# A change to a kernel

A Trainium2 kernel in Tile for eight cores. Each change is traced through the code before it is run; then its result is given, and at the end why.

## The inputs

From the reference program:

~~~python
kernel_name = 'mk_conv_preact_d2_conv_nhwc32_4b165c'
def setup_float32(seed: int = 0):
    np.random.seed(seed)
    _w = jnp.asarray
    def _rec_inputs():
        import jax
        import jax.numpy as jnp
        _gk = jax.random.key(0)
        x = -0.0002928 + 1 * jax.random.normal(jax.random.fold_in(_gk, 1), (16, 256, 32, 32), jnp.float32)
        return x
    x = _rec_inputs()
    def _L0_conv_setup():
        import jax, jax.numpy as jnp
        import numpy as np
        B, C, W, H = (16, 256, 32, 32)
        HEADS = 4
        key = jax.random.key(0)
        ks = jax.random.split(key, 9)
        d = C // HEADS
        return {'x': jax.random.normal(ks[0], (B, C, W, H), jnp.float32), 'Wq': jax.random.normal(ks[1], (C, C), jnp.float32) * 0.05, 'bq': jax.random.normal(ks[2], (C,), jnp.float32) * 0.05, 'Wk': jax.random.normal(ks[3], (C, C), jnp.float32) * 0.05, 'bk': jax.random.normal(ks[4], (C,), jnp.float32) * 0.05, 'Wv': jax.random.normal(ks[5], (C, C), jnp.float32) * 0.05, 'bv': jax.random.normal(ks[6], (C,), jnp.float32) * 0.05, 'rel_h': jax.random.normal(ks[7], (1, HEADS, d, 1, H), jnp.float32), 'rel_w': jax.random.normal(ks[8], (1, HEADS, d, W, 1), jnp.float32)}
    _L0_conv_all = _L0_conv_setup()
    _L0_conv_in = {k: v for k, v in _L0_conv_all.items() if k in ('Wq', 'bq', 'Wk', 'bk', 'Wv', 'bv', 'rel_h', 'rel_w', )}
    del _L0_conv_all
    def _L1_conv_setup():
        import jax, jax.numpy as jnp
        import numpy as np
        B, C, W, H = (16, 256, 32, 32)
        HEADS = 4
        key = jax.random.key(0)
        ks = jax.random.split(key, 9)
        d = C // HEADS
        return {'x': jax.random.normal(ks[0], (B, C, W, H), jnp.float32), 'Wq': jax.random.normal(ks[1], (C, C), jnp.float32) * 0.05, 'bq': jax.random.normal(ks[2], (C,), jnp.float32) * 0.05, 'Wk': jax.random.normal(ks[3], (C, C), jnp.float32) * 0.05, 'bk': jax.random.normal(ks[4], (C,), jnp.float32) * 0.05, 'Wv': jax.random.normal(ks[5], (C, C), jnp.float32) * 0.05, 'bv': jax.random.normal(ks[6], (C,), jnp.float32) * 0.05, 'rel_h': jax.random.normal(ks[7], (1, HEADS, d, 1, H), jnp.float32), 'rel_w': jax.random.normal(ks[8], (1, HEADS, d, W, 1), jnp.float32)}
    _L1_conv_all = _L1_conv_setup()
    _L1_conv_in = {k: v for k, v in _L1_conv_all.items() if k in ('Wq', 'bq', 'Wk', 'bk', 'Wv', 'bv', 'rel_h', 'rel_w', )}
    del _L1_conv_all
    return {
        "x": x,
        "L0_conv_Wq": _L0_conv_in["Wq"],
        "L0_conv_bq": _L0_conv_in["bq"],
        "L0_conv_Wk": _L0_conv_in["Wk"],
        "L0_conv_bk": _L0_conv_in["bk"],
        "L0_conv_Wv": _L0_conv_in["Wv"],
        "L0_conv_bv": _L0_conv_in["bv"],
        "L0_conv_rel_h": _L0_conv_in["rel_h"],
        "L0_conv_rel_w": _L0_conv_in["rel_w"],
        "L1_conv_Wq": _L1_conv_in["Wq"],
        "L1_conv_bq": _L1_conv_in["bq"],
        "L1_conv_Wk": _L1_conv_in["Wk"],
        "L1_conv_bk": _L1_conv_in["bk"],
        "L1_conv_Wv": _L1_conv_in["Wv"],
        "L1_conv_bv": _L1_conv_in["bv"],
        "L1_conv_rel_h": _L1_conv_in["rel_h"],
        "L1_conv_rel_w": _L1_conv_in["rel_w"],
    }
def setup_inputs():
    return {k: jnp.asarray(v).astype(jnp.bfloat16) for k, v in setup_float32(0).items()}
~~~

## The kernel

This version passes the check below.

~~~python
import concourse.bass as bass
import concourse.tile as tile
from concourse import mybir
from concourse.libnrt import PhysicalAddress, get_dma_mask_from_physical, logical_to_physical_core_id
BF = mybir.dt.bfloat16
F32 = mybir.dt.float32
I32 = mybir.dt.int32
ALU = mybir.AluOpType
AF = mybir.ActivationFunctionType
AX = mybir.AxisListType
ET = mybir.EngineType
NB = 2
HEADS, D = 4, 64
N = 1024
CT = 2
GROUPS = 16
PARTS = ((0, 512), (512, 256), (768, 256))
N_ARMS = 256
EPS = 1e-5
RECIP_LO, RECIP_HI = 1e-34, 1e25
WV_NORM = 100.0
CHECKS = 16 * 8 + 4
LNAMES = ("L0_conv_", "L1_conv_")
def input_shard_spec():
    return {"x": (("core_a", "core_b", "hbm"), None, None, None)}
class Net:
    def __init__(self, tc, ins, outs, fast, tag):
        self.tc, self.nc, self.ins, self.outs = tc, tc.nc, ins, outs
        self.fast, self.tag = fast, tag
        self.xh, self.vt, self.x1, self.zt, self.pt, self.ot, self.av = {}, {}, {}, {}, {}, {}, {}
        self.outt, self.ab, self.sq, self.gtmp = {}, {}, {}, {}
    def pools(self, stack):
        tc, t = self.tc, self.tag
        e = stack.enter_context
        self.const = e(tc.tile_pool(name=t + "const", bufs=1))
        self.work = e(tc.tile_pool(name=t + "work", bufs=2))
        PS = bass.MemoryType.PSUM
        self.ps_s = e(tc.tile_pool(name=t + "pss", bufs=2, space=PS))
        self.ps_av = e(tc.tile_pool(name=t + "psav", bufs=2, space=PS))
        self.ps_m = e(tc.tile_pool(name=t + "psm", bufs=2, space=PS))
    def load(self):
        nc, ins, cp = self.nc, self.ins, self.const
        self.x = [cp.tile([128, CT, N], BF, name=f"x{b}") for b in range(NB)]
        xin = ins["x"].rearrange("b (k p) w h -> b p k (w h)", p=128)
        nc.sync.dma_start(out=self.x[0][:, 0, :], in_=xin[0, :, 0, :])
        nc.scalar.dma_start(out=self.x[0][:, 1, 0:512], in_=xin[0, :, 1, 0:512])
        nc.sync.dma_start(out=self.x[0][:, 1, 512:N], in_=xin[0, :, 1, 512:N])
        nc.scalar.preload_act_table_set("natural_log_exp_and_others")
        self.wn = {(l, w): cp.tile([128, CT, 256], BF, name=f"wn{l}{w}") for l in range(2) for w in "qkv"}
        self.bqk16 = cp.tile([128, 2, HEADS], BF, name="bqk16")
        self.bv16 = cp.tile([128, 2, CT], BF, name="bv16")
        self.b0 = cp.tile([96, 2, D], BF, name="b0")
        self.rh = cp.tile([64, 2, HEADS, 32], BF, name="rh")
        self.rw = cp.tile([64, 2, HEADS, 32], BF, name="rw")
        def weight(l, w, q):
            q.dma_start(out=self.wn[l, w][:], in_=ins[LNAMES[l] + "W" + w].rearrange("(k p) c -> p k c", p=128))
        def rels(l, q):
            q.dma_start(out=self.rh[:, l], in_=ins[LNAMES[l] + "rel_h"].rearrange("a e d b h -> d (a e) (b h)"))
            q.dma_start(out=self.rw[:, l], in_=ins[LNAMES[l] + "rel_w"].rearrange("a e d w b -> d (a e) (w b)"))
        def biases(l, q):
            L = LNAMES[l]
            with nc.allow_non_contiguous_dma(reason="bias columns"):
                q.dma_start(out=self.bqk16[0:64, l], in_=ins[L + "bq"].rearrange("(e d) -> d e", d=D))
                q.dma_start(out=self.bqk16[64:128, l], in_=ins[L + "bk"].rearrange("(e d) -> d e", d=D))
                q.dma_start(out=self.bv16[:, l], in_=ins[L + "bv"].rearrange("(k p) -> p k", p=128))
        weight(0, "q", nc.sync)
        weight(0, "k", nc.sync)
        weight(0, "v", nc.sync)
        rels(0, nc.sync)
        for i, w in enumerate("qk"):
            nc.sync.dma_start(out=self.b0[64:96, i], in_=ins[LNAMES[0] + "b" + w][0:D].unsqueeze(0).to_broadcast([32, D]))
        nc.sync.dma_start(out=self.x[1][:], in_=xin[1])
        for l in range(2):
            biases(l, nc.sync)
        rels(1, nc.sync)
        for w in "qkv":
            weight(1, w, nc.sync)
        self.busy = cp.tile([128, 512], BF, name="busy")
        self.ident = cp.tile([128, 128], BF, name="ident")
        self.ones = cp.tile([128, 128], F32, name="ones")
        self.ones16 = cp.tile([128, 128], BF, name="ones16")
        self.eps = cp.tile([128, 1], F32, name="eps")
        self.zero = cp.tile([128, GROUPS], F32, name="zero")
        self.half = cp.tile([128, GROUPS], F32, name="half")
        nc.gpsimd.memset(self.half[:], -0.5)
        nc.vector.memset(self.busy[:], 0.0)
        nc.vector.memset(self.ident[:], 0.0)
        nc.gpsimd.affine_select(out=self.ident[:], in_=self.ident[:], compare_op=ALU.not_equal, fill=1.0,
                                base=0, pattern=[[-1, 128]], channel_multiplier=1)
        nc.vector.memset(self.ones16[:], 1.0)
        nc.vector.memset(self.ones[:], 1.0)
        nc.vector.memset(self.eps[:], EPS)
        nc.vector.memset(self.zero[:], 0.0)
        self.bqk = [cp.tile([128, HEADS], F32, name=f"bqk{l}") for l in range(2)]
        self.bv = [cp.tile([128, CT], F32, name=f"bv{l}") for l in range(2)]
        self.R = cp.tile([128, CHECKS], F32, name="recips")
        self.wz = [cp.tile([128, CT, HEADS, 128], BF, name=f"wz{l}") for l in range(2)]
        self.wv = [cp.tile([128, CT, 256], BF, name=f"wv{l}") for l in range(2)]
        self.y = [[cp.tile([128, 32, 32], BF, name=f"y{l}{h}") for h in range(HEADS)] for l in range(2)]
        self.st = {}
    def bias_casts(self, l):
        nc = self.nc
        nc.gpsimd.tensor_copy(self.bqk[l][:], self.bqk16[:, l])
        nc.gpsimd.tensor_copy(self.bv[l][:], self.bv16[:, l])
    def first_head(self):
        nc, cp, wk, x = self.nc, self.const, self.work, self.x[0]
        self.onehot = cp.tile([96, 32], BF, name="onehot")
        oneg = cp.tile([128, GROUPS], F32, name="oneg")
        gmean = cp.tile([128, 4, GROUPS, 2], F32, name="gmean")
        eye32 = cp.tile([32, 32], F32, name="eye32")
        with nc.allow_low_precision("one-hot"):
            nc.vector.tensor_reduce(self.onehot[:], self.ident[0:96].rearrange("p (a h) -> p h a", a=4), axis=AX.X,
                                    op=ALU.add)
        nc.vector.tensor_reduce(oneg[:], self.ident[:].rearrange("p (a g t) -> p g a t", a=4, t=2), axis=AX.XY,
                                op=ALU.add)
        nc.vector.tensor_scalar(gmean[:], oneg[:].unsqueeze(1).unsqueeze(3).to_broadcast([128, 4, GROUPS, 2]),
                                1.0 / (2 * 32 * 256), None, op0=ALU.mult)
        nc.vector.tensor_copy(eye32[:], self.ident[0:32, 0:32])
        hot = cp.tile([64, 4, 32], BF, name="hot")
        nc.vector.tensor_copy(hot[:], self.onehot[0:64].unsqueeze(1).to_broadcast([64, 4, 32]))
        sums = self.ps_av.tile([128, 2, 32], F32, name="tsums", tag="av")
        s = wk.tile([128, 2], F32, name="tsum", tag="tsum")
        def add_up(i, src, k, cs=range(8)):
            for c in cs:
                nc.tensor.matmul(sums[:, i], src[:, c * 128:(c + 1) * 128], self.ones16[:, 0:32],
                                 start=i == 0 and k == 0 and c == 0, stop=k == CT - 1 and c == 7,
                                 skip_group_check=True)
        sq = [wk.tile([128, N], BF, name=f"sqb{k}", tag=f"sqb{k}", bufs=1) for k in range(CT)]
        for c in (slice(0, 512), slice(512, 768)):
            nc.scalar.activation(sq[0][:, c], x[:, 0, c], AF.Square)
        for k, c in ((0, slice(768, N)), (1, slice(0, 512)), (1, slice(512, N))):
            nc.vector.tensor_tensor(sq[k][:, c], x[:, k, c], x[:, k, c], op=ALU.mult)
        early = self.ps_av.tile([128, 512], F32, name="early", tag="av")
        def warm(ps, *widths):
            for n in widths:
                nc.tensor.matmul(ps[:, 0:n], self.busy[:, 0:128], self.busy[:, 0:n], start=True, stop=True)
        warm(early, 512, 512, 512, 512, 256)
        add_up(0, x[:, 0], 0)
        warm(early, 512)
        add_up(0, x[:, 1], 1, range(4))
        add_up(1, sq[0], 0, (6, 7, 0, 1, 2, 3))
        add_up(0, x[:, 1], 1, range(4, 8))
        add_up(1, sq[1], 1, range(4))
        add_up(1, sq[0], 0, (4, 5))
        add_up(1, sq[1], 1, range(4, 8))
        nc.vector.tensor_copy(s[:], sums[:, :, 0])
        self.wtrans(0, "q", "s", (0,))
        self.wtrans(0, "k", "v", (0,))
        cps = self.ps_av.tile([128, 2], F32, name="cps", tag="av")
        nc.tensor.matmul(cps[:], gmean[:].rearrange("p a g t -> p (a g t)"), s[:], start=True, stop=True)
        (vevac,) = self.wtrans(0, "v", "s", (0,), True)
        wsp = self.ps_av.tile([64, 128], F32, name="wsp", tag="av")
        for k in range(CT):
            nc.tensor.matmul(wsp[:], self.ones16[:, 0:64], self.wz[0][:, k, 0, :], start=k == 0, stop=k == CT - 1)
        ztile = [self.ps_s.tile([128, 512], F32, name=f"zps0{hf}", tag="s") for hf in range(2)]
        zps = [ztile[hf][:] for hf in range(2)]
        wvt = self.ps_m.tile([64, 128], F32, name="wvt", tag="m")
        wvp = wvt[:]
        for hf in range(2):
            c = slice(hf * 512, hf * 512 + 512)
            for k in range(CT):
                nc.tensor.matmul(zps[hf], self.wz[0][:, k, 0, :], x[:, k, c], start=k == 0, stop=False)
        co = wk.tile([128, 8], F32, name="co", tag="co")
        nc.scalar.activation(co[:, 1:2], cps[:, 0:1], AF.Square)
        nc.vector.scalar_tensor_tensor(co[:, 2:3], cps[:, 1:2], co[:, 1:2], self.zero[:, 0:1], op0=ALU.subtract,
                                       op1=ALU.max)
        vevac()
        nmean = wk.tile([128, 1], F32, name="nmean", tag="nmean")
        nc.vector.tensor_scalar(nmean[:], cps[:, 0:1], -1.0, None, op0=ALU.mult)
        wsb = wk.tile([64, 128], F32, name="wsb", tag="wsb")
        fold = wk.tile([96, 128], BF, name="fold", tag="fold")
        nc.vector.tensor_scalar(wsb[:], wsp[:], nmean[0:64], None, op0=ALU.mult)
        nc.vector.tensor_copy(fold[0:64], wsb[:])
        for k in range(CT):
            nc.tensor.matmul(wvp, self.ones16[:, 0:64], self.wv[0][:, k, 0:128], start=k == 0, stop=k == CT - 1)
        vps = [self.ps_av.tile([128, 4, 128], F32, name=f"vps0{q}", tag="av") for q in range(2)]
        def raw_v(*js):
            for j in js:
                for k in range(CT):
                    nc.tensor.matmul(vps[j // 4][:, j % 4], x[:, k, j * 128:(j + 1) * 128], self.wv[0][:, k, 0:128],
                                     start=j % 4 == 0 and k == 0, stop=False, skip_group_check=True)
        raw_v(0)
        nc.vector.tensor_tensor(fold[32:64], wsb[32:64], fold[32:64], op=ALU.subtract)
        nc.scalar.activation(co[:, 3:4], co[:, 2:3], AF.Ln, bias=self.eps[:])
        nc.scalar.activation(co[:, 5:6], co[:, 3:4], AF.Exp, scale=-0.5)
        nc.scalar.activation(co[:, 4:5], co[:, 3:4], AF.Exp, scale=0.5)
        diag = wk.tile([32, 2, 32], F32, name="diag", tag="diag")
        nc.scalar.activation(diag[:, 0], eye32[:], AF.Copy, scale=co[0:32, 5:6])
        nc.scalar.activation(fold[64:96], self.b0[64:96].rearrange("p a d -> p (a d)"), AF.Copy, scale=co[64:96, 4:5])
        foldv = wk.tile([64, 128], BF, name="foldv", tag="foldv")
        nc.scalar.activation(foldv[:], wvp, AF.Copy, scale=nmean[0:64])
        nc.vector.tensor_tensor(co[:, 6:7], nmean[:], co[:, 5:6], op=ALU.mult)
        ab = [cp.tile([128, 32], F32, name=f"ab0{i}") for i in range(2)]
        rps = [self.ps_m.tile([128, 32], F32, name=f"rps{i}", tag="m")[:] for i in range(2)]
        nc.tensor.matmul(rps[0], self.ones[0:32], diag[:, 0], start=True, stop=True)
        nc.scalar.copy(ab[0][:], rps[0])
        nc.scalar.activation(diag[:, 1], eye32[:], AF.Copy, scale=co[0:32, 6:7])
        self.zt[0] = wk.tile([128, N], BF, name="z", tag="z", bufs=3)
        z = self.zt[0]
        yf = self.y[0][0][64:128].rearrange("p w h -> p (w h)")
        v3 = "p (w h) -> p w h"
        for hf in range(2):
            nc.tensor.matmul(zps[hf], fold[:], self.onehot[:].unsqueeze(1).to_broadcast([96, 16, 32]), start=False,
                             stop=True)
        nc.vector.scalar_tensor_tensor(foldv[32:64], wvp[32:64], nmean[32:64], foldv[32:64], op0=ALU.mult,
                                       op1=ALU.subtract)
        raw_v(1, 2)
        nc.tensor.matmul(rps[1], self.ones[0:32], diag[:, 1], start=True, stop=True)
        raw_v(3, 4, 5)
        def fold_v(q):
            nc.tensor.matmul(vps[q][:], hot[:].rearrange("p a h -> p (a h)"), foldv[:].unsqueeze(1).to_broadcast([64, 4, 128]), start=False, stop=True,
                             skip_group_check=True)
        for hf in range(2):
            c = slice(hf * 512, hf * 512 + 512)
            nc.vector.tensor_tensor(z[:, c].rearrange(v3, h=32), zps[hf].rearrange(v3, h=32),
                                    ab[0][:].unsqueeze(1).to_broadcast([128, 16, 32]), op=ALU.mult)
            if hf == 0:
                nc.scalar.copy(ab[1][:], rps[1])
            (nc.scalar.copy if hf == 0 else nc.vector.tensor_copy)(yf[:, c], z[0:64, c])
        self.more_v = [lambda: raw_v(6, 7), lambda: fold_v(0), lambda: fold_v(1)]
        self.first_v = [lambda q=q: nc.vector.tensor_scalar(
            self.vt[0][:, 4 * q:4 * q + 4, 0:2, 0:D], vps[q][:].rearrange("p j (e d) -> p j e d", d=D), co[:, 5:6], None,
            op0=ALU.mult) for q in range(2)]
        self.ab[0] = [ab[i][:].unsqueeze(1) for i in range(2)]
    def rel(self, l, h):
        shp = [64, 32, 32]
        self.nc.gpsimd.tensor_tensor(
            self.y[l][h][0:64], self.rh[:, l, h, :].unsqueeze(1).to_broadcast(shp),
            self.rw[:, l, h, :].unsqueeze(2).to_broadcast(shp), op=ALU.add)
    def wtrans(self, l, w, eng, kos=(0, 1), later=False):
        nc = self.nc
        evacs = []
        cp = nc.vector.tensor_copy if eng == "v" else nc.scalar.copy
        for ko in kos:
            ps = self.ps_m.tile([128, CT, 128], BF, name="wps", tag="m")
            for kc in range(CT):
                nc.tensor.transpose(ps[:, kc, :], self.wn[l, w][:, ko, kc * 128:(kc + 1) * 128], self.ident[:])
            if w == "v":
                dst, src = self.wv[l][:, :, ko * 128:(ko + 1) * 128], ps[:]
            else:
                o = 0 if w == "q" else 64
                dst, src = self.wz[l][:, :, 2 * ko:2 * ko + 2, o:o + 64], ps[:].rearrange("c k (e d) -> c k e d", d=D)
            evacs.append(lambda dst=dst, src=src: cp(dst, src))
            if not later:
                evacs.pop()()
        return evacs
    def gn_src(self, b, l):
        return self.x[b] if l == 0 else self.x1[b]
    def gn_square(self, b, l, k):
        x = self.gn_src(b, l)[:, k, :]
        sq = self.sq[b, k] = self.work.tile([128, N], F32, name="sq", tag="sq")
        self.nc.gpsimd.tensor_tensor(sq[:], x, x, op=ALU.mult)
    def gn_sums(self, b, l, k):
        nc, wk = self.nc, self.work
        x = self.gn_src(b, l)[:, k, :]
        if k == 0:
            self.st[b] = wk.tile([128, CT, 2, GROUPS], F32, name="st", tag="st")
        nc.vector.tensor_reduce(self.st[b][:, k, 0], x.rearrange("p (w g t) -> p g w t", g=GROUPS, t=2), axis=AX.XY,
                                op=ALU.add)
    def gn_squares(self, b, k):
        self.nc.vector.tensor_reduce(self.st[b][:, k, 1],
                                     self.sq[b, k][:].rearrange("p (w g t) -> p g w t", g=GROUPS, t=2), axis=AX.XY,
                                     op=ALU.add)
    def gn_both(self, b):
        pool, st = self.nc.gpsimd, self.st[b]
        both = self.work.tile([128, 2, GROUPS], F32, name="gboth", tag="gboth")
        self.both = [self.work.tile([128, 2, GROUPS], BF, name=f"gpair{i}", tag=f"gpair{i}") for i in range(2)]
        pool.tensor_tensor(both[:], st[:, 0], st[:, 1], op=ALU.add)
        pool.tensor_copy(self.both[0][:], both[:])
        pool.tensor_tensor(self.both[1][:], both[:], self.both[0][:], op=ALU.subtract)
    def gn_coef(self, b):
        nc, wk, st = self.nc, self.work, self.st[b]
        both = self.both
        ps = self.ps_m.tile([128, 2, GROUPS], F32, name="gnps", tag="m")
        for i in range(2):
            nc.tensor.matmul(ps[:], self.ones16[:], both[i][:], start=i == 0, stop=i == 1)
        m = wk.tile([128, 2, GROUPS], F32, name="gm", tag="gm")
        v = wk.tile([128, GROUPS], F32, name="gv", tag="gv")
        ab = wk.tile([128, 2, GROUPS], F32, name="gab", tag="gab")
        nc.vector.tensor_scalar(m[:], ps[:], 1.0 / (2 * 32 * 256), None, op0=ALU.mult)
        nc.vector.tensor_tensor(v[:], m[:, 0], m[:, 0], op=ALU.mult)
        nc.vector.tensor_tensor(v[:], m[:, 1], v[:], op=ALU.subtract)
        nc.vector.tensor_scalar(v[:], v[:], 0.0, EPS, op0=ALU.max, op1=ALU.add)
        self.gn = m, v, ab
    def gn_coef2(self, b):
        nc = self.nc
        m, v, ab = self.gn
        nc.gpsimd.tensor_tensor(ab[:, 0], v[:], self.half[:], op=ALU.pow)
        nc.gpsimd.tensor_tensor(ab[:, 1], m[:, 0], ab[:, 0], op=ALU.mult)
        nc.gpsimd.tensor_tensor(ab[:, 1], self.zero[:], ab[:, 1], op=ALU.subtract)
        self.ab[b] = [ab[:, i].unsqueeze(1).unsqueeze(3) for i in range(2)]
    def gn_apply(self, b, l, hf, parts=((0, 0), (0, 1), (1, 0), (1, 1)), sub=slice(0, 512)):
        nc, wk = self.nc, self.work
        x = self.gn_src(b, l)
        if hf == 0 and parts[0] == (0, 0) and sub.start == 0:
            self.xh[b] = wk.tile([128, CT, N], BF, name="xh", tag="xh", bufs=2)
        xh = self.xh[b]
        a, o = self.ab[b]
        if len(a.shape) == 4:
            view, shp = (lambda t: t.rearrange("p (w g t) -> p w g t", g=GROUPS, t=2)), [128, (sub.stop - sub.start) // 32, GROUPS, 2]
        else:
            view, shp = (lambda t: t.rearrange("p (w h) -> p w h", h=32)), [128, (sub.stop - sub.start) // 32, 32]
        c = slice(hf * 512 + sub.start, hf * 512 + sub.stop)
        for k, add in parts:
            e1 = nc.gpsimd if k else nc.vector
            if add:
                e1.tensor_tensor(view(xh[:, k, c]), view(self.gtmp[k][:, sub]), o.to_broadcast(shp), op=ALU.add)
            else:
                self.gtmp[k] = wk.tile([128, 512], F32, name="gtmp", tag=f"gtmp{k}", bufs=2)
                e1.tensor_tensor(view(self.gtmp[k][:, sub]), view(x[:, k, c]), a.to_broadcast(shp), op=ALU.mult)
    def projz(self, t, width=512):
        nc = self.nc
        b, l, h = self.unit(t)
        tiles = {}
        def step(half, c, k):
            if c == 0 and k == 0:
                if half == 0:
                    self.zt[t] = self.work.tile([128, N], BF, name="z", tag="z", bufs=3)
                tiles[half] = self.ps_m.tile([128, 512], F32, name="zps", tag="m")
            z, ps = self.zt[t], tiles[half]
            nc.tensor.matmul(ps[:, c:c + width], self.wz[l][:, k, h, :],
                             self.xh[b][:, k, half * 512 + c:half * 512 + c + width], start=k == 0, stop=k == CT - 1)
            if c + width == 512 and k == CT - 1:
                cols = slice(half * 512, half * 512 + 512)
                nc.vector.tensor_scalar(z[:, cols], ps[:], self.bqk[l][:, h:h + 1], None, op0=ALU.add)
                yf = self.y[l][h][64:128].rearrange("p w h -> p (w h)")
                nc.vector.tensor_copy(yf[:, cols], z[0:64, cols])
        return [lambda a=(half, c, k): step(*a) for half in range(2) for c in range(0, 512, width) for k in range(CT)]
    def value_tile(self, b):
        v = self.vt[b] = self.work.tile([128, 8, HEADS, D + 1], BF, name="vt", tag="vt", bufs=2)
        self.nc.gpsimd.memset(v[:, :, :, D:D + 1], 1.0)
    def projv(self, b, l):
        nc = self.nc
        tiles = {}
        def step(j):
            jp, i = j // 2, j % 2
            if j == 0:
                self.value_tile(b)
            if i == 0:
                tiles[jp] = self.ps_m.tile([128, 2, HEADS, D], F32, name="vps", tag="m")
            ps = tiles[jp]
            for k in range(CT):
                nc.tensor.matmul(ps[:, i].rearrange("p e d -> p (e d)"), self.xh[b][:, k, j * 128:(j + 1) * 128],
                                 self.wv[l][:, k, :], start=k == 0, stop=k == CT - 1)
            if i == 1:
                nc.vector.tensor_copy(self.vt[b][:, 2 * jp:2 * jp + 2, :, 0:D], ps[:])
        return [lambda j=j: step(j) for j in range(8)]
    def projv_pair(self, b, l, e0):
        nc = self.nc
        tiles = {}
        def step(j):
            q, i = j // 4, j % 4
            if i == 0:
                tiles[q] = self.ps_m.tile([128, 4, 2, D], F32, name="vps", tag="m")
            ps = tiles[q]
            for k in range(CT):
                nc.tensor.matmul(ps[:, i].rearrange("p e d -> p (e d)"), self.xh[b][:, k, j * 128:(j + 1) * 128],
                                 self.wv[l][:, k, e0 * D:e0 * D + 128], start=k == 0, stop=k == CT - 1)
            if i == 3:
                nc.vector.tensor_copy(self.vt[b][:, 4 * q:4 * q + 4, e0:e0 + 2, 0:D], ps[:])
        return [lambda j=j: step(j) for j in range(8)]
    def unit(self, t):
        b, l = ((0, 0), (1, 0), (0, 1), (1, 1))[t // 4]
        return b, l, t % 4
    def score(self, t, j):
        nc = self.nc
        b, l, h = self.unit(t)
        if j == 0:
            self.pt[t] = self.work.tile([128, 8, N], BF, name="pt", tag="pt", bufs=3)
        ps = self.ps_s.tile([128, N], F32, name="sps", tag="s")
        yf = self.y[l][h][:].rearrange("p w h -> p (w h)")
        for i in range(2):
            c = slice(i * 512, i * 512 + 512)
            nc.tensor.matmul(ps[:, c], self.zt[t][:, j * 128:(j + 1) * 128], yf[:, c], start=True, stop=True)
        nc.scalar.activation(self.pt[t][:, j], ps[:], AF.Exp)
    def score_last(self, t, s):
        nc = self.nc
        b, l, h = self.unit(t)
        if s == 0:
            self.pt[t] = self.work.tile([128, 8, N], BF, name="pt", tag="pt", bufs=3)
        part = (0, 0, 0, 0, 1, 1, 2, 2)[s]
        c0, w = PARTS[part]
        blocks = N // w
        j0 = (s - (0, 4, 6)[part]) * blocks
        ps = self.ps_s.tile([128, blocks, w], F32, name="sps", tag="s")
        q = self.y[l][h][:].rearrange("p w h -> p (w h)")[:, c0:c0 + w]
        for i in range(blocks):
            nc.tensor.matmul(ps[:, i], self.zt[t][:, (j0 + i) * 128:(j0 + i + 1) * 128], q, start=True, stop=True)
        step = blocks // 2 if s == 7 else blocks
        for i in range(0, blocks, step):
            nc.scalar.activation(self.pt[t][:, j0 + i:j0 + i + step, c0:c0 + w], ps[:, i:i + step], AF.Exp)
    def score_safe(self, t, m):
        nc, wk = self.nc, self.work
        b, l, h = self.unit(t)
        if m == 0:
            self.pt[t] = wk.tile([128, 8, N], BF, name="pt", tag="pt", bufs=3)
        ps = self.ps_s.tile([128, N], F32, name="sps", tag="s")
        yf = self.y[l][h][:].rearrange("p w h -> p (w h)")
        for i in range(2):
            nc.tensor.matmul(ps[:, i * 512:(i + 1) * 512], yf[:, m * 128:(m + 1) * 128],
                             self.zt[t][:, i * 512:(i + 1) * 512], start=True, stop=True)
        mx = wk.tile([128, 1], F32, name="mx", tag="mx")
        nc.vector.tensor_reduce(mx[:], ps[:], axis=AX.X, op=ALU.max)
        nc.vector.tensor_scalar(mx[:], mx[:], -1.0, None, op0=ALU.mult)
        pr = wk.tile([128, N], BF, name="pr", tag="pr")
        nc.scalar.activation(pr[:], ps[:], AF.Exp, bias=mx[:])
        for q in range(2):
            tp = self.ps_m.tile([128, 4, 128], BF, name="ptp", tag="m")
            for i in range(4):
                j = 4 * q + i
                nc.tensor.transpose(tp[:, i, :], pr[:, j * 128:(j + 1) * 128], self.ident[:])
            nc.vector.tensor_copy(self.pt[t][:, 4 * q:4 * q + 4, m * 128:(m + 1) * 128], tp[:])
    def attnv(self, t, m, js=range(8)):
        nc = self.nc
        b, l, h = self.unit(t)
        if m % 4 == 0 and js[0] == 0:
            self.av[t] = self.ps_av.tile([128, 4, D + 1], F32, name="av", tag="av")
        av = self.av[t]
        for j in js:
            nc.tensor.matmul(av[:, m % 4, :], self.pt[t][:, j, m * 128:(m + 1) * 128], self.vt[b][:, j, h, :],
                             start=j == 0 and (t > 0 or m in (0, 4)), stop=j == 7, skip_group_check=t == 0)
        if m % 4 == 3 and js[-1] == 7:
            self.normalize(t, m - 3, 4, av)
    def attnv_last(self, t, part, js):
        nc = self.nc
        b, l, h = self.unit(t)
        c0, w = PARTS[part]
        m0, n = c0 // 128, w // 128
        if js[0] == 0:
            self.av[t, part] = self.ps_av.tile([128, n, D + 1], F32, name="av", tag="av")
        av = self.av[t, part]
        for j in js:
            for i in range(n):
                m = m0 + i
                nc.tensor.matmul(av[:, i, :], self.pt[t][:, j, m * 128:(m + 1) * 128], self.vt[b][:, j, h, :],
                                 start=j == 0 and i == 0, stop=j == 7, skip_group_check=True)
        if js[-1] == 7:
            self.normalize(t, m0, n, av)
    def normalize(self, t, m0, n, av):
        nc = self.nc
        if t % 2 == 0 and m0 == 0:
            self.ot[t // 2] = self.work.tile([128, 8, 128], BF, name="o", tag="o", bufs=3)
        o = self.ot[t // 2]
        r = self.R[:, t * 8 + m0:t * 8 + m0 + n]
        nc.vector.reciprocal(r, av[:, :, D])
        c0 = (t % 2) * D
        nc.vector.tensor_tensor(o[:, m0:m0 + n, c0:c0 + D], av[:, :, 0:D], r.unsqueeze(2).to_broadcast([128, n, D]),
                                op=ALU.mult)
    def finish(self, t, half, rows=slice(0, 128), cols=None, split=False):
        cols = cols or slice(half * 512, half * 512 + 512)
        width = cols.stop - cols.start
        nc = self.nc
        b, l, h = self.unit(t)
        k = h // 2
        tiles = []
        def step(q):
            if q == 0:
                tiles.append(self.ps_m.tile([128, width], BF, name="fps", tag="m"))
            ps = tiles[0]
            for i in range(q * width // 256, (q + 1) * width // 256):
                nc.tensor.transpose(ps[0:rows.stop, i * 128:(i + 1) * 128],
                                    self.ot[t // 2][:, cols.start // 128 + i, 0:rows.stop], self.ident[:])
            if q == 1 and not split:
                evac()
        def evac():
            ps = tiles[0]
            if l == 0:
                if k == 0 and half == 0:
                    self.x1[b] = self.work.tile([128, CT, N], F32, name="x1", tag="x1", bufs=2)
                base, o = self.x[b], self.x1[b][:, k, cols]
            else:
                if half == 0 and rows.start == 0:
                    self.outt[b, k] = self.work.tile([128, N], BF, name="outt", tag="outt", bufs=4)
                base, o = self.x1[b], self.outt[b, k][rows, cols]
            nc.vector.scalar_tensor_tensor(o, ps[rows], self.bv[l][rows, k:k + 1], base[rows, k, cols], op0=ALU.add,
                                           op1=ALU.add)
        return [lambda q=q: step(q) for q in range(2)] + ([evac] if split else [])
    def value_norms(self):
        nc = self.nc
        for l in range(2):
            r = self.R[:, 128 + 2 * l:130 + 2 * l]
            nc.vector.tensor_reduce(r, self.wn[l, "v"][:], axis=AX.X, op=ALU.add, apply_absolute_value=True)
            nc.vector.tensor_scalar(r, r, RECIP_HI / WV_NORM, 1.0, op0=ALU.mult, op1=ALU.add)
    def count_good(self, i, lo, hi):
        nc, wk = self.nc, self.work
        eng = nc.gpsimd if i else nc.vector
        if i == 0:
            self.good = wk.tile([128, 1], BF, name="good", tag="good")
        g = wk.tile([128, hi - lo], BF, name="inwin", tag=f"inwin{i}")
        eng.tensor_scalar(g[:], self.R[:, lo:hi], RECIP_LO, None, op0=ALU.is_ge)
        if i:
            h = wk.tile([128, hi - lo], BF, name="below", tag="below")
            eng.tensor_scalar(h[:], self.R[:, lo:hi], RECIP_HI, None, op0=ALU.is_le)
            self.good2 = [g, h]
        else:
            eng.scalar_tensor_tensor(g[:], self.R[:, lo:hi], RECIP_HI, g[:], op0=ALU.is_le, op1=ALU.mult)
            with nc.allow_low_precision("counts up to 120"):
                eng.tensor_reduce(self.good[:], g[:], axis=AX.X, op=ALU.add)
FULL = slice(0, 128)
def schedule(net, ship, flag, done):
    fill = {}
    def at(t, j, f):
        fill.setdefault((t, j), []).append(f)
    halves = [(t, m, js) for t in range(13) for m in range(8) for js in (range(4), range(4, 8))]
    halves = iter(halves[0:8:2] + halves[1:8:2] + halves[8:])
    for s in (6, 7):
        for _ in range(2):
            at(0, s, lambda a=next(halves): net.attnv(*a))
    fewer = {(1, 2), (1, 3), (1, 4), (1, 5), (2, 6), (2, 7), (5, 4), (5, 5), (9, 2), (9, 3), (9, 4), (9, 5)}
    more = {(1, 6), (2, 5), (7, 0), (7, 1), (10, 6), (10, 7), (11, 0), (11, 1)}
    for g in range(10, 114):
        s = divmod(g, 8)
        for _ in range(2 - (s in fewer) + (s in more)):
            at(*s, lambda a=next(halves): net.attnv(*a))
    for m, j in enumerate((2, 3, 3, 4, 4, 5, 5, 6)):
        at(14, j, lambda m=m: net.attnv(13, m))
    for m, j in enumerate((1, 1, 1, 1, 2, 2, 3, 3)):
        at(15, j, lambda m=m: net.attnv(14, m))
    at(15, 2, lambda: send_half(0))
    at(15, 5, lambda: send_half(1))
    at(15, 7, lambda: send_last(0))
    for part, j0, slot in ((0, 0, 4), (0, 4, 5), (1, 0, 7), (1, 4, 7), (2, 0, 8)):
        at(15, slot, lambda part=part, j0=j0: net.attnv_last(15, part, range(j0, j0 + 4)))
    for k in range(CT):
        at(0, 2 + 3 * k, lambda k=k: net.gn_square(1, 0, k))
        at(1, 3 * k, lambda k=k: net.gn_sums(1, 0, k))
        at(1, 2 + 3 * k, lambda k=k: net.gn_squares(1, k))
    at(1, 7, lambda: net.gn_both(1))
    at(2, 1, lambda: net.gn_coef(1))
    at(2, 1, lambda: net.gn_coef2(1))
    for h in range(HEADS):
        at(3, 2 * h, lambda h=h: net.rel(1, h))
    for h in range(2, HEADS):
        at(0, 2 * h, lambda h=h: net.rel(0, h))
    at(0, 2, lambda: net.gn_apply(0, 0, 1, ((0, 0), (0, 1))))
    for i, w in enumerate("qkv"):
        for ko in range(2):
            at(*((5, 6), (5, 7), (6, 0), (6, 2), (6, 6), (6, 7))[2 * i + ko], lambda w=w, ko=ko: net.wtrans(1, w, "v", (ko,)))
    for hf in range(2):
        at(2, 6 + hf, lambda hf=hf: net.gn_apply(1, 0, hf))
    def spread(t, slots, steps):
        for j, f in zip(slots, steps):
            at(t + j // 8, j % 8, f)
    for t in range(16):
        b, l, h = net.unit(t)
        if h == 0:
            if t == 0:
                spread(0, (0, 2, 2), [lambda i=i: net.more_v[i]() for i in range(3)])
                for j, w in ((7, "v"), (5, "q"), (6, "k")):
                    at(0, j, lambda w=w: net.wtrans(0, w, "v", (1,)))
                spread(0, (3, 4), [lambda q=q: net.first_v[q]() for q in range(2)])
                spread(t, (12, 12, 13, 13, 22, 22, 23, 23), net.projv_pair(b, l, 2))
            else:
                spread(t, (0, 0, 2, 2, 4, 4, 6, 6), net.projv(b, l))
        if t + 1 < 16:
            if t == 0:
                spread(t, (1, 1, 5, 5), net.projz(t + 1))
            elif h == 0:
                spread(t, (1, 3, 5, 5), net.projz(t + 1))
            elif h == 2:
                spread(t - 1, range(7, 15) if t == 14 else range(6, 14), net.projz(t + 1, 256))
            elif h == 3:
                spread(t, (3, 4, 5, 6) if t > 3 else (1, 4, 5, 6), net.projz(t + 1))
            else:
                spread(t, (0, 1, 4, 5) if t in (5, 9) else (0, 1, 2, 3), net.projz(t + 1))
        if t % 2 == 1 and t < 12:
            k = h // 2
            steps = net.finish(t, 0) + net.finish(t, 1)
            if l == 0 and h == 3:
                spread(t + 2, (2, 2, 3, 3), steps)
                done_at = 3
            else:
                done_at = 6 if t == 11 else 7
                spread(t + 2, (3, 4, 5, 6) if t == 11 else (2, 3, 7, 7), steps)
            if l == 1:
                at(t + 2, done_at, lambda b=b, k=k: ship(net, b, k, FULL, slice(0, N)))
            else:
                spread(t + 2, (done_at + 1, done_at + 1, done_at + (4 if h == 3 else 8)),
                       [lambda b=b, k=k: net.gn_square(b, 1, k), lambda b=b, k=k: net.gn_sums(b, 1, k),
                        lambda b=b, k=k: net.gn_squares(b, k)])
                if h == 3:
                    at(t + 3, 1, lambda b=b: net.gn_both(b))
                    at(t + 3, 3, lambda b=b: net.gn_coef(b))
                    at(t + 3, 3, lambda b=b: net.gn_coef2(b))
                    for hf in range(2):
                        at(t + 3 + hf, (7 if t == 7 else 6) if hf == 0 else 1, lambda b=b, hf=hf: net.gn_apply(b, 1, hf))
    def send_head(t, hf):
        rows = slice(64 * (t % 2), 64 * (t % 2) + 64)
        for f in net.finish(t, hf, rows):
            f()
        if hf == 1:
            ship(net, 1, 0, rows, slice(0, N))
    def send_half(hf):
        for f in net.finish(14, hf, slice(0, 64)):
            f()
        ship(net, 1, 1, slice(0, 64), slice(512 * hf, 512 * hf + 512))
    def last_part(part):
        c0, w = PARTS[part]
        return slice(64, 128), slice(c0, c0 + w)
    def send_last(part):
        for f in net.finish(15, 0, *last_part(part)):
            f()
        ship(net, 1, 1, *last_part(part))
    for t, slots in ((12, (1, 3)), (13, (7, 8))):
        for hf in range(2):
            at(14 + slots[hf] // 8, slots[hf] % 8, lambda t=t, hf=hf: send_head(t, hf))
    at(13, 0, net.value_norms)
    at(15, 4, lambda: net.count_good(0, 0, 120))
    net.load()
    with net.tc.manual_schedule(engines={ET.PE, ET.Activation, ET.DVE, ET.Pool, ET.SP}):
        net.value_tile(0)
        net.rel(0, 0)
        net.first_head()
        for c in (0, 256):
            net.gn_apply(0, 0, 0, ((0, 0), (0, 1)), slice(c, c + 256))
        net.gn_apply(0, 0, 0, ((1, 0), (1, 1)))
        net.bias_casts(0)
        net.gn_apply(0, 0, 1, ((1, 0), (1, 1)))
        net.bias_casts(1)
        net.rel(0, 1)
        for t in range(16):
            for j in range(9):
                if j < 8:
                    (net.score_last if t == 15 else net.score)(t, j)
                for f in fill.get((t, j), []):
                    f()
        *turn, evac = net.finish(15, 0, *last_part(1), split=True)
        net.attnv_last(15, 2, (4, 5))
        net.attnv_last(15, 2, (6, 7))
        for f in turn:
            f()
        net.count_good(1, 120, CHECKS)
        evac()
        ship(net, 1, 1, *last_part(1))
        for f in net.finish(15, 0, *last_part(2)):
            f()
        flag(net)
        ship(net, 1, 1, *last_part(2))
        done(net)
def schedule_safe(net, ship):
    net.load()
    for l in range(2):
        net.bias_casts(l)
        for w in "qkv":
            net.wtrans(l, w, "v")
        for h in range(HEADS):
            net.rel(l, h)
    for t in range(16):
        b, l, h = net.unit(t)
        if h == 0:
            for k in range(CT):
                net.gn_square(b, l, k)
                net.gn_sums(b, l, k)
                net.gn_squares(b, k)
            net.gn_both(b)
            net.gn_coef(b)
            net.gn_coef2(b)
            for hf in range(2):
                net.gn_apply(b, l, hf)
            for f in net.projv(b, l):
                f()
        for f in net.projz(t):
            f()
        for m in range(8):
            net.score_safe(t, m)
        for m in range(8):
            net.attnv(t, m)
        if t % 2 == 1:
            for f in net.finish(t, 0) + net.finish(t, 1):
                f()
            if l == 1:
                ship(net, b, h // 2)
SHIPS = 9
def kernel_body(tc, ins, outs):
    from contextlib import ExitStack
    nc = tc.nc
    out = outs[0]
    dram = nc.dram_tensor("recv", [2, 8, 128, N], BF)
    groups = [list(range(8))]
    outv = out.rearrange("(r b) (k p) w h -> r b k p (w h)", b=NB, p=128)
    def arms(engines):
        for arm in tc.SwitchCoreId(engines, n=N_ARMS):
            rank = arm.logical % 8
            node = arm.node_id_4 & 1
            dst = logical_to_physical_core_id(arm.logical - rank, node, trn_type="TRN2")
            yield arm, rank, dst
    def fast(passed):
        with ExitStack() as stack:
            keep = stack.enter_context(tc.tile_pool(name="keep", bufs=1))
            late = [keep.tile([128, 8, N // 4 if i > 1 else N], BF, name=f"late{i}") for i in range(4)]
            counts = keep.tile([1, CHECKS - 119], F32, name="counts")
            flag = keep.tile([1, 1], F32, name="flag")
            flags = keep.tile([1, 8, 1], F32, name="flags")
            cc = stack.enter_context(tc.collective(replica_groups=groups, sems=11,
                                                   shared_outs=[dram[:], late[0][:], late[1][:], late[2][:], late[3][:], flags[:]]))
            net = Net(tc, ins, outs, True, "f")
            net.pools(stack)
            count = [0]
            def ship(net, b, k, rows, cols):
                i = count[0]
                count[0] += 1
                sem = cc.sems[i]
                src = net.outt[b, k][rows, cols]
                def land(r):
                    return dram[i, r] if i < 2 else late[i - 5][rows, r] if i > 6 else late[k][rows, r, cols]
                if i < 7:
                    for part in ([slice(0, 512), slice(512, 768), slice(768, N)] if i == 0 else [cols]):
                        nc.sync.dma_start(out=outv[0, b, k, rows, part], in_=net.outt[b, k][rows, part])
                for arm, rank, dst in arms([ET.Pool]):
                    pa = PhysicalAddress.from_phys(dst)
                    if rank:
                        mask = get_dma_mask_from_physical(arm.pa.phys, dst)
                        cc.remote_dma(land(rank), src, remote_sem=sem, pid=pa.pnc, routing_id=arm.pa.rid,
                                      dma_engine_mask=mask, local_sem=cc.sems[10])
                    else:
                        got = [land(r) for r in range(1, 8)]
                        if i == 0:
                            cc.wait_entry_barrier(synchronizes=got)
                        cc.wait_inc(sem, 3 * 16 + 4 * 8, acquire=got)
                for arm, rank, dst in arms([ET.SP]):
                    if rank == 0:
                        if i < 2:
                            nc.sync.dma_start(out=outv[1:8, b, k], in_=dram[i, 1:8])
                        else:
                            nc.sync.dma_start(out=outv[1:8, b, k, rows, cols].rearrange("r p n -> p r n"),
                                              in_=late[i - 5][rows, 1:8] if i > 6 else late[k][rows, 1:8, cols])
            def send_flag(net):
                n = CHECKS - 120
                ps = net.ps_av.tile([1, 1 + n], F32, name="cnt", tag="av")
                nc.tensor.matmul(ps[:, 0:1], net.ones16[:, 0:1], net.good[:], start=True, stop=True)
                for i in range(2):
                    nc.tensor.matmul(ps[:, 1:1 + n], net.ones16[:, 0:1], net.good2[i][:], start=i == 0, stop=i == 1)
                nc.scalar.activation(counts[:], ps[:], AF.Copy, accum_out=flag[:])
                nc.scalar.dma_start(out=outv[0, 1, 1, 64:128, 512:N], in_=net.outt[1, 1][64:128, 512:N])
                cc.remote_dma_broadcast_einops(flags[:], flag[:], remote_sem=cc.sems[9], repeat="R p f -> S p R f",
                                                local_sem=cc.sems[10])
            def done(net):
                cc.wait_inc(cc.sems[9], 16, acquire=[flags[:]])
                with nc.allow_low_precision("counts"):
                    nc.vector.tensor_reduce(passed[:], flags[:], axis=AX.XY, op=ALU.add)
                flag_inc = nc.gpsimd.remote_dma_broadcast_local_sem_inc
                for arm, rank, dst in arms([ET.Pool]):
                    mine = SHIPS * get_dma_mask_from_physical(arm.pa.phys, dst).bit_count() if rank else 0
                    cc.wait_inc(cc.sems[10], mine + flag_inc, block_collective=True,
                                acquire_for_writing=[flag[:]] + [net.outt[b, k][:] for b in range(NB) for k in range(CT)])
            schedule(net, ship, send_flag, done)
    def safe():
        with ExitStack() as stack:
            keep = stack.enter_context(tc.tile_pool(name="skeep", bufs=1))
            every = [keep.tile([128, 8, N], BF, name=f"every{i}") for i in range(2)]
            net = Net(tc, ins, outs, False, "g")
            net.pools(stack)
            count = [0]
            def ship(net, b, k):
                buf = every[count[0] % 2]
                count[0] += 1
                with tc.collective(replica_groups=groups, shared_outs=[buf[:]], sems=1) as cc:
                    cc.remote_dma_broadcast_einops(buf[:], net.outt[b, k][:], remote_sem=cc.sems[0],
                                                   repeat="R p f -> S p R f")
                    cc.wait_inc(cc.sems[0], 16, acquire=[buf[:]])
                nc.sync.dma_start(out=outv[:, b, k].rearrange("r p n -> p r n"), in_=buf[:])
            schedule_safe(net, ship)
    with tc.tile_pool(name="verdict", bufs=1) as vp:
        passed = vp.tile([1, 1], I32, name="passed")
        fast(passed)
        count = nc.values_load(passed[0:1, 0:1])
        with tc.If(count != 8 * 128 * (120 + 2 * (CHECKS - 120)), preferred_fallthrough_block=False):
            safe()
def kernel(tc, ins, outs):
    kernel_body(tc, ins, outs)
~~~

## The check

Each version is built for the chip and then run in the instruction-level simulator with its race detector on. The run must end, and the outputs must be finite and agree with the reference within bounds. A version can fail by a data race, a semaphore race, a deadlock, NaN or inf, wrong values, a read of memory that it has not written, or a refusal by the build. The simulator fills memory that was never written with NaN and refuses most reads of bytes that still belong to an earlier tile. Tile gives a tile its slot at its first write; tiles of one tag take their slots in the order in which the code first writes them, while other ready work may be reordered; a deadlock over slots is found when the kernel is built.

## Change 1, to the kernel above

~~~diff
--- before.py
+++ after.py
@@ -503,10 +503,9 @@
         fill.setdefault((t, j), []).append(f)
     halves = [(t, m, js) for t in range(13) for m in range(8) for js in (range(4), range(4, 8))]
     halves = iter(halves[0:8:2] + halves[1:8:2] + halves[8:])
-    for s in (6, 7):
-        for _ in range(2):
-            at(0, s, lambda a=next(halves): net.attnv(*a))
-    fewer = {(1, 2), (1, 3), (1, 4), (1, 5), (2, 6), (2, 7), (5, 4), (5, 5), (9, 2), (9, 3), (9, 4), (9, 5)}
+    for s in (6, 7, 8, 9):
+        at(s // 8, s % 8, lambda a=next(halves): net.attnv(*a))
+    fewer = {(1, 2), (1, 3), (1, 4), (1, 5), (2, 0), (2, 1), (5, 4), (5, 5), (9, 2), (9, 3), (9, 4), (9, 5)}
     more = {(1, 6), (2, 5), (7, 0), (7, 1), (10, 6), (10, 7), (11, 0), (11, 1)}
     for g in range(10, 114):
         s = divmod(g, 8)
@@ -526,16 +525,16 @@
         at(1, 3 * k, lambda k=k: net.gn_sums(1, 0, k))
         at(1, 2 + 3 * k, lambda k=k: net.gn_squares(1, k))
     at(1, 7, lambda: net.gn_both(1))
-    at(2, 1, lambda: net.gn_coef(1))
-    at(2, 1, lambda: net.gn_coef2(1))
+    at(2, 2, lambda: net.gn_coef(1))
+    at(2, 2, lambda: net.gn_coef2(1))
     for h in range(HEADS):
         at(3, 2 * h, lambda h=h: net.rel(1, h))
     for h in range(2, HEADS):
         at(0, 2 * h, lambda h=h: net.rel(0, h))
-    at(0, 2, lambda: net.gn_apply(0, 0, 1, ((0, 0), (0, 1))))
+    at(0, 1, lambda: net.gn_apply(0, 0, 1, ((0, 0), (0, 1))))
     for i, w in enumerate("qkv"):
         for ko in range(2):
-            at(*((5, 6), (5, 7), (6, 0), (6, 2), (6, 6), (6, 7))[2 * i + ko], lambda w=w, ko=ko: net.wtrans(1, w, "v", (ko,)))
+            at(*((2, 6), (2, 7), (3, 0), (3, 1), (6, 6), (6, 7))[2 * i + ko], lambda w=w, ko=ko: net.wtrans(1, w, "v", (ko,)))
     for hf in range(2):
         at(2, 6 + hf, lambda hf=hf: net.gn_apply(1, 0, hf))
     def spread(t, slots, steps):
@@ -545,16 +544,16 @@
         b, l, h = net.unit(t)
         if h == 0:
             if t == 0:
-                spread(0, (0, 2, 2), [lambda i=i: net.more_v[i]() for i in range(3)])
-                for j, w in ((7, "v"), (5, "q"), (6, "k")):
-                    at(0, j, lambda w=w: net.wtrans(0, w, "v", (1,)))
-                spread(0, (3, 4), [lambda q=q: net.first_v[q]() for q in range(2)])
-                spread(t, (12, 12, 13, 13, 22, 22, 23, 23), net.projv_pair(b, l, 2))
+                spread(0, (0, 1, 2), [lambda i=i: net.more_v[i]() for i in range(3)])
+                for j, w in ((10, "v"), (7, "q"), (7, "k")):
+                    at(j // 8, j % 8, lambda w=w: net.wtrans(0, w, "v", (1,)))
+                spread(0, (3, 5), [lambda q=q: net.first_v[q]() for q in range(2)])
+                spread(t, (12, 12, 13, 13, 16, 16, 17, 17), net.projv_pair(b, l, 2))
             else:
                 spread(t, (0, 0, 2, 2, 4, 4, 6, 6), net.projv(b, l))
         if t + 1 < 16:
             if t == 0:
-                spread(t, (1, 1, 5, 5), net.projz(t + 1))
+                spread(t, (3, 4, 5, 6), net.projz(t + 1))
             elif h == 0:
                 spread(t, (1, 3, 5, 5), net.projz(t + 1))
             elif h == 2:
~~~

### Trace

1. The hunks, in order.
- `for s in (6, 7, 8, 9)`: the first four `attnv` halves of unit 0 go one each to (0,6), (0,7), (1,0), (1,1); `fewer` exchanges (2,6), (2,7) for (2,0), (2,1). Touches PSUM tag "av", `pt`, `vt`.
- `gn_coef(1)` and `gn_coef2(1)` go from (2,1) to (2,2): PSUM tag "m", `gm`, `gv`, `gab`.
- The k=0 part of `gn_apply(0, 0, 1, ...)` goes from (0,2) to (0,1): `xh[0]` columns 512..1023, tag "gtmp0".
- `wtrans(1, ...)` for q and k goes to (2,6), (2,7), (3,0), (3,1): tag "m", `wz[1]`.
- `more_v` to (0,0), (0,1), (0,2); layer 0 `wtrans` for heads 2 and 3 to (1,2) for v and (0,7) for q and k; `first_v` to (0,3), (0,5); second half of `projv_pair` to (2,0), (2,1).
- `projz(1)` to (0,3), (0,4), (0,5), (0,6).

2. The count of halves. There are 13*16 = 208. The new text uses 4, then 104 trips of 2, minus 12 in `fewer`, plus 8 in `more`: 4 + 208 - 12 + 8 = 208. `next(halves)` neither runs dry nor leaves any over.
Running totals: 4 after (1,1); 8 after (1,5); 11 after (1,6); 13 after (1,7); 14 and 15 after (2,0) and (2,1); 17, 19, 21, 24 after (2,2) to (2,5); 26 and 28 after (2,6) and (2,7). The old text also reaches 28 after (2,7) (15, 17, 19, 21, 23, 26, 27, 28). From (3,0) on the sequence is the same.

3. Does an `attnv` read a `pt` block before it is scored? The (0,6) to (1,1) calls read j = 0..3 for m = 0..3; `score(0,3)` comes long before. At (1,2) m=0 reads j = 4..7, scored by (0,7). Unit 1's first half is number 17, at (2,2); all of unit 1 was scored by (1,7). The last half of unit 1, number 32, falls at (3,1), and `finish(1, 0)` begins at (3,2). Reads follow writes.
`pt` has three slots: `score(3,0)` needs the slot of `pt[0]`, whose sixteenth half is at (2,2). That is before (3,0).

4. Is the accumulation for unit 0 still sound with the calls spread over four slots? `start=j == 0 and (t > 0 or m in (0, 4))` makes m=0, j=0 the only clearing matmul of the bank. The Trainium skill's PSUM page says such a matmul clears the bits of the whole bank over the written quadrants, and that later matmuls without it overwrite where the bit is clear and add where it is set. Calls m = 1, 2, 3 use disjoint columns, so each j=0 overwrites and the rest add. The work now in between, `projz(2)` at (1,0) and (1,1) among it, goes to other banks. No second start enters this bank. The next four m take the next "av" tile with its own start at m=4.

5. The "av" slots (two). Before unit 0 the holders are `vps00` and `vps01`. Their writes: `raw_v(6, 7)` at (0,0), `fold_v(0)` at (0,1), `fold_v(1)` at (0,2). `raw_v` for j = 0..5 is inside `first_head`, so `fold_v(0)` at (0,1) follows all of j = 0..3, and `fold_v(1)` follows j = 4..7.
`first_v` reads bank 0 at (0,3) and bank 1 at (0,5). The first `av` tile at (0,6) needs only the slot freed at (0,3). The second, at m=4 after half 8, comes at (1,6). No slot wait points forward in the code.

6. Does `vt[0]` hold its values in time? Heads 0 and 1, j = 0..3 are written at (0,3) and read from (0,6). Blocks j = 4..7 are written at (0,5) and read from (1,2). Heads 2 and 3 are written by `projv_pair` at (1,5) and (2,1); unit 2 begins with half 33, at (3,2). It holds with a whole unit to spare.

7. Does `projv_pair` find its weights? It reads `wv[0][:, k, 128:256]`, written by `wtrans(0, "v", "v", (1,))`, now at (1,2). Slots 12 and 13 are (1,4) and (1,5), later. `projz(2)` reads head 2 of `wz[0]` at (1,0); the q and k transposes sit at (0,7), just before. `projz(3)` starts at (1,6). All have a prior writer.

8. `projz(1)`: step half 0 reads columns 0..511 of `xh[0]`, written before the loop for both k. Half 1 at (0,5) and (0,6) reads columns 512..1023: k=1 written before the loop, k=0 at (0,1). It uses head 1 of `wz[0]`, written in `first_head` since `ko = 0` covers heads 0 and 1. `zt[1]` and the lower part of `y[0][1]` are complete at (0,6); `score(1,0)` follows.
The moved `gn_apply` at (0,1) has `hf == 1`, so no new `xh` is allocated; its operands `ab[0][0]` and `ab[0][1]` come from `first_head`. Its `gtmp0` tile is consumed in the same call.

9. The "m" slots (two), the riskiest place. With the engines in code order, a third tile opened while two still have PE work to come would hang.
- (0,3)-(0,4) and (0,5)-(0,6): one `zps` each. (0,7): two `wps` opened and emptied in turn.
- (1,0)-(1,1) `zps`; (1,2) `wps` emptied at once beside `zps` of (1,2)-(1,3). At most two.
- (1,4)-(1,5): `vps` alone.
- (1,6)-(2,1): `projz(3, 256)` half 0 stays open, since its eight steps run (1,6) to (2,5). At (2,0) `projv_pair` j=4 opens the second, emptied at j=7 in (2,1). Both slots are full through (2,1).
Does `gnps` collide there? It would have been a third tile at the old place (2,1), though perhaps after both evacuations' issue; it now opens at (2,2), when both are emptied.
- (2,2)-(2,5): half 1 of `projz(3)` beside `gnps`, which its `tensor_scalar` empties in that call.
- (2,6), (2,7), (3,0): single `wps`. (3,1): `wps` emptied before `projz(4)` opens its tile, which lasts to (3,4); `finish(1, 0)` holds the other at (3,2)-(3,3). Two at most.

10. Does later normalisation still get its coefficients? `gn_both(1)` is at (1,7), `gn_coef(1)` then `gn_coef2(1)` at (2,2) in registration order, `gn_apply(1, 0, 0)` at (2,6). No other `gn_coef` runs between, so `self.both` and `self.gn` belong to batch 1. `xh[1]` takes the second of two "xh" slots.

11. `wtrans(1, ...)` earlier: `wn[1, "q"]` and `wn[1, "k"]` are loaded in `net.load()`, in single-slot tiles, and `wz[1]` has its own storage, read first by projections for unit 8. A late DMA only delays PE through the tracked dependency. No new operand type, engine, semaphore or allocation appears, and `ship`, `SHIPS` and the wait counts are untouched.

12. Weighing. No fault remains from steps 2 to 11. The riskiest new access is the second `vps` tile at (2,0) while `projz(3)` holds the other "m" slot; it is closed by `if i == 3:` emptying it at (2,1) and by `at(2, 2, lambda: net.gn_coef(1))`. The forecast is a pass.

Verdict before the run: it passes the check (chance of passing: 95 in 100).

### Result

The version passed the check.

## Why change 1 passed

A near version deadlocked:

~~~text
concourse.bass_interp.DeadlockException: Deadlock detected!
Tile wps_771 (needed by I-772, InstMatmult from kernel.py::237) is waiting for a slot of tag 'm' of pool 'fpsm' (bufs=2); all of that tag's slots are held by fps_756, zps_740.
If the tiles on a line above must be live at the same time, raise bufs= for their tag or give some of them another tag.
Core 0, ins I-773, InstMatmult from kernel.py::237 deadlocked waiting for instruction I-772, InstMatmult from kernel.py::237 to start in instruction I-773
Core 0, ins I-774, InstTensorCopy from kernel.py::243 deadlocked waiting for instruction I-772, InstMatmult from kernel.py::237 to complete in instruction I-774
[cut]
~~~

From that version to this one:

~~~diff
--- before.py
+++ after.py
@@ -535,5 +535,5 @@
     for i, w in enumerate("qkv"):
         for ko in range(2):
-            at(*((2, 4), (2, 7), (3, 0), (3, 3), (6, 6), (6, 7))[2 * i + ko], lambda w=w, ko=ko: net.wtrans(1, w, "v", (ko,)))
+            at(*((2, 6), (2, 7), (3, 0), (3, 1), (6, 6), (6, 7))[2 * i + ko], lambda w=w, ko=ko: net.wtrans(1, w, "v", (ko,)))
     for hf in range(2):
         at(2, 6 + hf, lambda hf=hf: net.gn_apply(1, 0, hf))
~~~

The place that could most easily break is tag "m", two PSUM slots, with the layer 1 `wtrans` calls moved among projections. Deciding rule, from the code and the message: on engines kept in code order, a third "m" tile may not be opened while two are open and each still needs a later instruction on the same engine, here PE, before its slot is free.

`projz(4)` runs at slots (1, 4, 5, 6) of unit 3, so its first `zps` is open from (3,1) to (3,4). `finish(1, 0)` opens `fps` at (3,2) and evacuates it at (3,3).

The near version had the second k transpose at (3,3). Within a slot, calls run in registration order, and `wtrans` is registered before the `finish` and `projz` steps. `wps` was therefore asked for before the second `finish` step, with `zps` also open. That is the message: "all of that tag's slots are held by fps_756, zps_740". The message omits the units, but of the two differing slots only (3,3) fits: no `fps` is opened before (3,2), so (2,4) had none.

Here `(2, 6), (2, 7), (3, 0), (3, 1)` keeps them apart: at (3,1) `wps` comes before `projz(4)` opens its tile, and `evacs.pop()()` empties it in the same call. The near deadlock was found before any program ran; no chip run of either version is shown.

The trace in hindsight. The forecast was right. Step 9 decided it: it traced the "m" tiles slot by slot and found the deciding place, namely that at (3,1) `wps` is "emptied before `projz(4)` opens its tile" and that `finish(1, 0)` holds the other slot only from (3,2) to (3,3).

Step 9 has one false remark, on the old `gn_coef` place: "though perhaps after both evacuations' issue". At (2,1) `gn_coef` is registered before the loop over units, so it would come before both evacuations. The finding for (2,2) is unaffected.

The counts in steps 2 and 3 recompute: 208 halves, 28 after (2,7), 32 after (3,1). The pass settles the slot doubts, which the build checks.

To carry over. When a call that opens a tile of a two-slot tag is moved in a hand-ordered schedule, list which tiles of that tag are open at the new slot, including the registration order inside that slot.
